# A change to a kernel

A Trainium2 kernel in raw Bass. Each change is traced through the code before it is run; then its result is given, and at the end why.

## The inputs

From the reference program:

~~~python
kernel_name = 'mk_vit_tower_postln_d1_tok_img768_r4_eac02f'
~~~

The reference program's inputs, by name, type and shape:

~~~text
x: float32 [16, 96, 96, 3]
L0_tok_W: float32 [768, 192]
L0_tok_b: float32 [192]
L0_attn_w_qkv: float32 [2304, 192]
L0_attn_w_out: float32 [192, 768]
L0_attn_b_out: float32 [192]
L0_attn_scale: float32 [12]
L0_ffn_Wr: float32 [192, 8]
L0_ffn_br: float32 [8]
L0_ffn_Wgu: float32 [8, 192, 384]
L0_ffn_bgu: float32 [8, 384]
L0_ffn_Wd: float32 [8, 192, 192]
L0_ffn_bd: float32 [8, 192]
~~~

## The kernel

This version passes the check below. Parts that the changes do not touch are left out, as marked.

~~~python
import math
import concourse.bass as bass
from concourse import mybir
from contextlib import ExitStack
D = 192
DA, DB = 128, 64
PD, NC = 768, 6
B, SEQ = 16, 36
T = B * SEQ
TH = T // 2
H, DH = 12, 64
NP = H // 2
E, FI = 8, 192
NPAIR = E // 2
NT = 3 * NPAIR
IMG = 3
GRP = IMG * SEQ
SIZES = [GRP] * (B // IMG) + [SEQ * (B % IMG)] * (B % IMG > 0)
GU_ORDER = [3, 0, 1, 2]
OFFS = [GRP * g for g in range(len(SIZES))]
NG = len(SIZES)
BANK = 512
HB = 4
NB = H // HB
LN_EPS, NORM_EPS = 1e-5, 1e-8
ALPHA, LIMIT = 1.702, 7.0
MASKED = -2.0 ** 126
C_TOKB, C_SCALE, C_BR, C_BGU, C_IOTA, C_WR, C_BD = 0, 2, 8, 16, 40, 48, 64
C_SMALL = C_BD + D
BOUT_ROW = 64
STG = 4
STGW = 768
XW = T + 2 * 128
TD = 96
ND = T // TD
def vit_layer(nc, xT, w_tok, w_qkv_a, w_qkv_b, w_out, w_gu_a, w_gu_b, w_down, small, out):
    f32, f32r, bf16, u32 = mybir.dt.float32, mybir.dt.float32r, mybir.dt.bfloat16, mybir.dt.uint32
    ALU = mybir.AluOpType
    ACT = mybir.ActivationFunctionType
    X = mybir.AxisListType.X
    ctx = ExitStack()
    with ctx:
        def sb(name, shape, dt=f32):
            return ctx.enter_context(nc.sbuf_tensor(name, shape, dt))
        def sem(name):
            return ctx.enter_context(nc.semaphore(name))
        def f(ap):
            return ap.bitcast(f32)
        reg_a = sb("reg_a", [128, 15696], f32r)
# ... lines 50 to 55 left out
        minus_r = sb("minus_r", [128, 128], f32r)
        fold_r = sb("fold_r", [128, 128], f32r)
        small_hi = sb("small_hi", [128, 16 + D], f32r)
        small_lo = sb("small_lo", [128, 16 + D], f32r)
        filler = sb("filler", [128, BANK], bf16)
        mask_l = sb("mask_l", [128, GRP], bf16)
        mask_r = sb("mask_r", [128, HB * GRP], bf16)
        xw = reg_a[:, 0:NC * 2 * XW].rearrange("p (s k n) -> p s k n", s=NC, k=2)
        V = reg_a[:, 0:NG * 2 * PD].rearrange("p (g k n) -> p g k n", g=NG, k=2)
        Q = reg_a[:, 9216:9216 + 2 * NP * GRP].rearrange("p (k m n) -> p k m n", k=2, m=NP)
        K = reg_a[:, 10512:10512 + 4 * NP * GRP].rearrange("p (k m a n) -> p k m a n", k=2, m=NP, a=2)
        PT = reg_a[:, 13104:13104 + 2 * H * GRP].rearrange("p (k n) -> p k n", k=2)
        acts = reg_a[:, 0:2 * NT * T].rearrange("p (a c k n) -> p a c k n", a=2, c=NT, k=2)
        wqkv = reg_b[:, 0:4 * 3 * PD].rearrange("p (s c k n) -> p s c k n", s=3, c=2, k=2)
        wgu = reg_b[:, :].rearrange("p (s c k n) -> p s c k n", s=NPAIR, c=2, k=2)
        wout = reg_c[:, 0:2 * NC * D].rearrange("p (s k c n) -> p s k c n", s=2, k=2, c=3)
        hT = reg_c[:, 2304:2304 + 3 * T].rearrange("p (k n) -> p k n", k=3)
        oT = reg_c[:, 4032:4032 + 2 * NP * GRP].rearrange("p (k m n) -> p k m n", k=2, m=NP)
        wd = reg_c[:, 0:2 * NT * D].rearrange("p (s k c n) -> p s k c n", s=4, k=2, c=3)
        stage = sb("stage", [128, STG, STGW])
        reg_q = sb("reg_q", [128, 12 * T])
        qk_raw = reg_q[:, :].rearrange("p (m n) -> p m n", m=12)
# ... lines 78 to 80 left out
        Pr = sb("Pr", [128, 2, H * GRP])
# ... lines 82 to 89 left out
        ident = sb("ident", [128, 128])
# ... lines 91 to 110 left out
        ps = ctx.enter_context(nc.psum_tensor("ps", [128, 8, BANK], f32))
        def halves(bank):
            return ps[:, bank:bank + 2, 0:TH]
        def two(ap):
            return ap.rearrange("p (a n) -> p a n", a=2)
        s_stage = [sem(f"s_stage{i}") for i in range(STG)]
        s_xst = [sem(f"s_xst{i}") for i in range(NC)]
        s_small = sem("s_small")
        s_out = [sem(f"s_out{i}") for i in range(2)]
        (s_filler, s_fill, s_sel, s_const, s_smprep, s_smhi, s_smlo, s_xhi, s_xlo, s_whi, s_wlo, s_w6lo, s_tok, s_hthi, s_htlo,
         s_qk, s_raw, s_sq, s_ssq, s_ssk, s_sshi, s_sslo, s_nsum, s_nsqrt, s_nln, s_r, s_v, s_vhi, s_vlo,
         s_qn, s_kn, s_kn0, s_klo0, s_eps0, s_rec0, s_r0, s_qhi, s_qlo, s_khi, s_klo, s_s, s_mx, s_sub, s_e, s_rinv, s_p, s_pt, s_pthi, s_ptlo, s_pv,
         s_ohi, s_olo, s_op, s_st, s_mv, s_ve, s_rstd, s_h1, s_ht1, s_h1hi, s_h1lo, s_rt, s_lg, s_top, s_ti,
         s_gap, s_egap, s_rs, s_p1, s_p2, s_sel2, s_w2, s_wt, s_wthi, s_wtlo, s_gu, s_g, s_sig, s_glu, s_wbc,
         s_glw, s_u, s_act, s_ahi, s_alo, s_dn, s_zst, s_zmv, s_zve, s_zrstd, s_res) = [
            sem(n) for n in (
                "s_filler s_fill s_sel s_const s_smprep s_smhi s_smlo s_xhi s_xlo s_whi s_wlo s_w6lo s_tok s_hthi s_htlo "
                "s_qk s_raw s_sq s_ssq s_ssk s_sshi s_sslo s_nsum s_nsqrt s_nln s_r s_v s_vhi s_vlo "
                "s_qn s_kn s_kn0 s_klo0 s_eps0 s_rec0 s_r0 s_qhi s_qlo s_khi s_klo s_s s_mx s_sub s_e s_rinv s_p s_pt s_pthi s_ptlo s_pv "
                "s_ohi s_olo s_op s_st s_mv s_ve s_rstd s_h1 s_ht1 s_h1hi s_h1lo s_rt s_lg s_top s_ti "
                "s_gap s_egap s_rs s_p1 s_p2 s_sel2 s_w2 s_wt s_wthi s_wtlo s_gu s_g s_sig s_glu s_wbc "
                "s_glw s_u s_act s_ahi s_alo s_dn s_zst s_zmv s_zve s_zrstd s_res").split()]
        pieces = []
        for c in range(NC):
            pieces.append(([(xT[c], 0, 128, 0, T), (w_tok[c], 0, 128, T, 256)], XW, xstage[:, c], xw[:, c]))
        def add_weight(loads, n, dst):
            pieces.append((loads, n, stage[:, (len(pieces) - NC) % STG, 0:n], dst))
        for s in range(3):
# ... lines 139 to 147 left out
        P_QKV, P_OUT = NC, NC + 6
        P_GU = P_OUT + 2
        P_DN = P_GU + 2 * NPAIR
# ... lines 151 to 153 left out
        def arrival(k):
            return (s_xst[k] if k < NC else s_stage[(k - NC) % STG]), arrived[k]
        def w_ready(k):
            return k - NC
# ... lines 158 to 160 left out
        def slot_read(use):
            n = uses.index(use)
            if n < 4:
                return None
            kind, j = uses[n - 4]
            return {"qk": s_raw, "sum": s_nsqrt, "v": s_vlo}[kind], j + 1
        def down_bank(j):
            return 3 + j if j < ND // 2 else j - ND // 2
        def gu_bank(a, c, u):
            return 6 + u if a == 1 and c % 2 and u < 2 else u
# ... lines 171 to 186 left out
                sp.wait_ge(s_out[i], 16 * (ND // 2))
        @block.gpsimd
        def _(pool):
            nc.gpsimd.memset(filler[:, :], 0.0).then_inc(s_filler, 1)
            for t, value in ((ident[:, :], 0.0), (fold_f, 0.0), (onehot_f, 0.0), (mask_lf, 0.0), (half[:, :], -0.5),
                             (euler[:, :], math.e)):
                nc.gpsimd.memset(t, value).then_inc(s_fill, 1)
            nc.gpsimd.memset(mask_rf, MASKED).then_inc(s_fill, 1)
            pool.wait_ge(s_fill, 7)
            nc.gpsimd.memset(f(K[64:128, :, :, 0]), 0.0).then_inc(s_fill, 1)
            pool.wait_ge(s_fill, 8)
            nc.gpsimd.memset(f(K[0:64, :, :, 1]), 0.0).then_inc(s_fill, 1)
            pool.wait_ge(s_fill, 9)
            def fill(ap, base, pattern, value, n):
                pool.wait_ge(s_sel, n)
                nc.gpsimd.affine_select(out=ap, in_=ap, compare_op=ALU.not_equal, fill=value, base=base,
                                        pattern=pattern, channel_multiplier=1).then_inc(s_sel, 1)
            nc.gpsimd.affine_select(out=ident[:, :], in_=ident[:, :], compare_op=ALU.not_equal, fill=1.0, base=0,
                                    pattern=[[-1, 128]], channel_multiplier=1).then_inc(s_sel, 1)
            fold3 = fold_f.rearrange("p (a n) -> p a n", a=2)
            fill(fold3, 0, [[0, 2], [-1, 64]], 1.0, 1)
            fill(fold3, -64, [[0, 2], [-1, 64]], 1.0, 2)
# ... lines 209 to 212 left out
            def w_lo(k):
                _, n, place, dst = pieces[k]
                pool.wait_ge(*arrival(k))
                pool.wait_ge(s_whi, w_ready(k) + 1)
                if P_GU + 2 <= k:
                    pool.wait_ge(s_v, NG)
                if P_DN <= k:
                    pool.wait_ge(s_op, NG)
                nc.gpsimd.tensor_tensor(dst[:, 1, :], place, f(dst[:, 0, :]), ALU.subtract).then_inc(s_wlo, 1)
            for k in range(P_QKV + 1, P_QKV + 6):
                w_lo(k)
            for m in range(7, 12):
                pool.wait_ge(s_sq, m + 1)
                if m > 7:
                    pool.wait_ge(s_ssk, m - 7)
                nc.gpsimd.tensor_tensor(ss[:, 1], ss[:, 1], sq[:, m % 2], ALU.add).then_inc(s_ssk, 1)
            for k in range(P_OUT, P_GU + 2):
                w_lo(k)
            def k_norm(g):
                n, o = SIZES[g], OFFS[g]
                kk = qk_raw[:, NP:2 * NP, o:o + n]
                if g == 1:
                    pool.wait_ge(s_r, 2)
                    pool.wait_ge(s_raw, 12)
                nc.gpsimd.tensor_tensor(kk, kk, rnorm[:, 1:2, o:o + n].to_broadcast([128, NP, n]),
                                        ALU.mult).then_inc(s_kn, 1)
            def k_lo(g):
                n, o = SIZES[g], OFFS[g]
                pool.wait_ge(s_kn, g)
                pool.wait_ge(s_khi, 2 * (g + 1))
                pool.wait_ge(s_s, g)
                for a in range(2):
                    r = slice(64 * a, 64 * a + 64)
                    if a == 1:
                        pool.wait_ge(s_klo, 2 * g - 1)
                    nc.gpsimd.tensor_tensor(K[r, 1, :, a, 0:n], qk_raw[r, NP:2 * NP, o:o + n], f(K[r, 0, :, a, 0:n]),
                                            ALU.subtract).then_inc(s_klo, 1)
                pool.wait_ge(s_klo, 2 * g)
            def probs(g):
                n = SIZES[g]
                pool.wait_ge(s_rinv, g + 1)
                pool.wait_ge(s_e, H * (g + 1))
                pp = Pr[0:n, g % 2, 0:H * n].rearrange("p (h j) -> p h j", h=H)
                nc.gpsimd.tensor_tensor(pp, pp, rinv[0:n, :].unsqueeze(2).to_broadcast([n, H, n]),
                                        ALU.mult).then_inc(s_p, 1)
            def root(g, n, ve, done):
                pool.wait_ge(ve, g + 1)
                nc.gpsimd.tensor_tensor(rstd[0:n, :], var_e[0:n, :], half[0:n, :], ALU.pow).then_inc(done, 1)
            def gap_exp(g):
                n = SIZES[g]
                pool.wait_ge(s_gap, g + 1)
                nc.gpsimd.tensor_tensor(rt[0:n, 3:4], euler[0:n, :], rt[0:n, 2:3], ALU.pow).then_inc(s_egap, 1)
            def expert(a, c):
                u = NT * a + c
                t = tmp[:, u % 4]
                pool.wait_ge(s_g, u + 1)
                pool.wait_ge(s_sig, u + 1)
                nc.gpsimd.tensor_tensor(t[:, 1], t[:, 0], t[:, 1], ALU.mult).then_inc(s_glu, 1)
                pool.wait_ge(s_wbc, u + 1)
                pool.wait_ge(s_glu, u + 1)
                nc.gpsimd.tensor_tensor(t[:, 1], t[:, 1], t[:, 2], ALU.mult).then_inc(s_glw, 1)
            for i in range(-1, 19):
                for c in {7: (1,), 8: (3,), 11: (7,), 14: (9,)}.get(i, ()):
                    expert(0, c)
                for c in {6: (3,)}.get(i, ()):
                    w_lo(P_GU + 2 + c)
                if 0 <= i < NG - 1:
                    k_lo(i + 1)
                for c in {18: (11,)}.get(i, ()):
                    expert(0, c)
                for c in {5: (1,)}.get(i, ()):
                    w_lo(P_GU + 2 + c)
                if 3 <= i < NG + 3:
                    gap_exp(i - 3)
                for c in {4: (0,), 5: (2,), 7: (4,)}.get(i, ()):
                    w_lo(P_GU + 2 + c)
                for c in {8: (4, 5), 10: (6,), 11: (8,), 14: (10,)}.get(i, ()):
# ... lines 290 to 308 left out
        def _(act):
            def w_hi(k):
                _, n, place, dst = pieces[k]
                act.wait_ge(*arrival(k))
                if k >= P_DN:
                    act.wait_ge(s_op, NG)
                elif k >= P_GU + 2:
                    act.wait_ge(s_v, NG)
                nc.scalar.activation(dst[:, 0, :], place, ACT.Copy).then_inc(s_xhi if k < NC else s_whi, 1)
            w_hi(0)
            act.wait_ge(s_small, 16)
            nc.scalar.activation(small_hi[:, :], sm[:, C_WR:C_SMALL], ACT.Copy).then_inc(s_smhi, 1)
            for c in range(1, NC):
                w_hi(c)
# ... lines 323 to 328 left out
            def root(t):
                act.wait_ge(s_nsum, t + 1)
                nc.scalar.activation(two(rnorm[:, t]), halves(slot["sum", t]), ACT.Sqrt).then_inc(s_nsqrt, 1)
            def ss_hi(t):
                act.wait_ge(s_ssk if t else s_ssq, 5)
                nc.scalar.activation(ss_r[:, t, 0], ss[:, t], ACT.Copy).then_inc(s_sshi, 1)
            act.wait_ge(s_const, 1)
            w_next = P_QKV + 2
            for m in range(12):
# ... lines 338 to 340 left out
                if m % 6 >= 3:
                    act.wait_ge(s_ssk if m >= 6 else s_ssq, m % 6 - 2)
                dst = ss[:, m // 6] if m % 6 == 0 else sq[:, m % 2]
                if m in (7, 8):
# ... lines 345 to 350 left out
            def v_hi(g):
                n = SIZES[g]
                act.wait_ge(s_v, g + 1)
                nc.scalar.activation(V[0:n, g, 0].rearrange("p (a n) -> p a n", a=2),
                                     ps[0:n, slot["v", g]:slot["v", g] + 2, 0:PD // 2], ACT.Copy).then_inc(s_vhi, 1)
            def norm_ln(t):
                act.wait_ge(s_nsqrt, t + 1)
                nc.scalar.activation(rnorm[:, t, GRP:T], rnorm[:, t, GRP:T], ACT.Ln, bias=small_eps[:, :]).then_inc(s_nln, 1)
            def norm_exp(t):
                act.wait_ge(s_nln, t + 1)
                nc.scalar.activation(rnorm[:, t, GRP:T], rnorm[:, t, GRP:T], ACT.Exp, scale=-0.5).then_inc(s_r, 1)
            def k_hi(g):
                n, o = SIZES[g], OFFS[g]
                if g == 0:
                    act.wait_ge(s_kn0, 1)
                else:
                    act.wait_ge(s_kn, g)
                    act.wait_ge(s_s, g)
                for a in range(2):
                    r = slice(64 * a, 64 * a + 64)
                    nc.scalar.activation(K[r, 0, :, a, 0:n], qk_raw[r, NP:2 * NP, o:o + n], ACT.Copy).then_inc(s_khi, 1)
            def q_hi(g):
                n, o = SIZES[g], OFFS[g]
                act.wait_ge(s_qn, g + 1)
                if g >= 1:
                    act.wait_ge(s_s, g)
                nc.scalar.activation(Q[:, 0, :, 0:n], qk_raw[:, 0:NP, o:o + n], ACT.Copy).then_inc(s_qhi, 1)
            def o_hi(g):
                n = SIZES[g]
                act.wait_ge(s_pv, g + 1)
                if g >= 1:
                    act.wait_ge(s_op, g)
                for a in range(2):
                    nc.scalar.activation(oT[64 * a:64 * a + 64, 0, :, 0:n].rearrange("p (b m) n -> p b m n", b=NB),
                                         ps[64 * a:64 * a + 64, 3:6, 0:HB * n].rearrange(
                                             "p b (m a n) -> p b m a n", m=2, a=2)[:, :, :, a], ACT.Copy)\
                        .then_inc(s_ohi, 1)
            def pt_hi(g):
                n = SIZES[g]
                act.wait_ge(s_pt, g + 1)
                if g >= 1:
                    act.wait_ge(s_pv, g)
                for b in range(NB):
                    nc.scalar.activation(PT[0:n, 0, b * HB * n:(b + 1) * HB * n], ps[0:n, 3 + b, 0:HB * n],
                                         ACT.Copy).then_inc(s_pthi, 1)
            def h1_hi(g):
                n, o = SIZES[g], OFFS[g]
                act.wait_ge(s_ht1, g + 1)
                nc.scalar.activation(h1T[:, 0:2, o:o + n], ps[:, 7, 0:2 * n].rearrange("p (k n) -> p k n", k=2),
                                     ACT.Copy).then_inc(s_h1hi, 1)
            def exps(g):
                n = SIZES[g]
                act.wait_ge(s_sub, g + 1)
                if g >= 1:
                    if g >= 2:
                        act.wait_ge(s_pt, g - 1)
                    act.wait_ge(s_rinv, g)
                for h in range(H):
                    nc.scalar.activation(Pr[0:n, g % 2, h * n:(h + 1) * n], ps[0:n, h // HB, (h % HB) * n:(h % HB + 1) * n],
                                         ACT.Exp, accum_out=psum_e[0:n, h:h + 1])\
                        .then_inc(s_e, 1)
            def w_hi_t(g):
                n, o = SIZES[g], OFFS[g]
                act.wait_ge(s_wt, g + 1)
                nc.scalar.activation(w2T[:, o:o + n], ps[0:40, 7, 256:256 + n], ACT.Copy).then_inc(s_wthi, 1)
            def expert(a, c):
                u = NT * a + c
                t = tmp[:, u % 4]
                act.wait_ge(s_g, u + 1)
                if u >= 4:
                    act.wait_ge(s_act, u - 3)
                nc.scalar.activation(t[:, 1], t[:, 0], ACT.Sigmoid, scale=ALPHA).then_inc(s_sig, 1)
                act.wait_ge(s_gu, 3 * u + 3)
                nc.scalar.activation(t[:, 2], ps[:, gu_bank(a, c, 2), 0:TH], ACT.Copy).then_inc(s_wbc, 1)
                if u >= 1:
                    act_hi(u - 1)
            def act_hi(u):
                act.wait_ge(s_act, u + 1)
                if u == NT:
                    act.wait_ge(s_pv, NG)
                nc.scalar.activation(acts[:, u // NT, u % NT, 0], tmp[:, u % 4, 4], ACT.Copy).then_inc(s_ahi, 1)
            def first_root(t):
                act.wait_ge(s_rec0, t + 1)
                nc.scalar.activation(rnorm[:, t, 0:GRP], rnorm[:, t, 0:GRP], ACT.Sqrt).then_inc(s_r0, 1)
            ss_hi(1)
            first_root(0)
            v_hi(0)
            v_hi(1)
            root(1)
            q_hi(0)
            first_root(1)
            v_hi(2)
            k_hi(0)
            v_hi(3)
            norm_ln(0)
            norm_ln(1)
            norm_exp(0)
            norm_exp(1)
            v_hi(4)
            v_hi(5)
            for i in range(0, 18):
                for c in {9: (3,), 13: (8,), 14: (10,)}.get(i, ()):
# ... lines 453 to 456 left out
                    exps(i - 1)
                for c in {7: (0,)}.get(i, ()):
                    expert(0, c)
                if 2 <= i < NG + 2:
                    o_hi(i - 2)
                for c in {8: (2,), 10: (5, 6), 17: (11,)}.get(i, ()):
                    expert(0, c)
                for c in {3: (0,), 5: (2, 3), 6: (4,), 8: (5,)}.get(i, ()):
                    w_hi(P_GU + 2 + c)
                if i < NG - 1:
                    k_hi(i + 1)
                if i < NG - 1:
                    q_hi(i + 1)
                for c in {9: (4,), 13: (9,)}.get(i, ()):
                    expert(0, c)
                if 4 <= i < NG + 4:
                    w_hi_t(i - 4)
                for c in {11: (7,)}.get(i, ()):
                    expert(0, c)
                if 1 <= i < NG + 1:
                    pt_hi(i - 1)
                if 3 <= i < NG + 3:
# ... lines 479 to 488 left out
        def _(dve):
            def x_lo(c):
                _, n, place, dst = pieces[c]
                dve.wait_ge(*arrival(c))
                dve.wait_ge(s_xhi if c < NC else s_whi, c + 1 if c < NC else 1)
                nc.vector.tensor_tensor(dst[:, 1, :], place, f(dst[:, 0, :]), ALU.subtract)\
                    .then_inc(s_xlo if c < NC else s_w6lo, 1)
            x_lo(0)
            dve.wait_ge(s_small, 16)
            nc.vector.reciprocal(inv_scale[:, :], sm[:, C_SCALE:C_SCALE + NP]).then_inc(s_smprep, 1)
            nc.vector.tensor_scalar_add(bup1[:, :], sm[:, C_BGU:C_BGU + 2 * NT].rearrange(
                "p (s u k) -> p s u k", s=NPAIR, u=2)[:, :, 1], 1.0).then_inc(s_smprep, 1)
            dve.wait_ge(s_smhi, 1)
            nc.vector.tensor_tensor(small_lo[:, :], sm[:, C_WR:C_SMALL], f(small_hi[:, :]),
                                    ALU.subtract).then_inc(s_smlo, 1)
            nc.vector.memset(small_eps[:, :], NORM_EPS)
            nc.vector.memset(w2[:, :], 0.0)
# ... lines 506 to 508 left out
            nc.vector.scalar_tensor_tensor(out=two(hT[:, 2]), in0=halves(4), scalar=sm[:, C_TOKB:C_TOKB + 1],
                                           in1=two(f(hT[:, 0])), op0=ALU.add, op1=ALU.subtract).then_inc(s_htlo, 1)
            dve.wait_ge(s_hthi, 2)
            up = slice(64, 128)
            nc.vector.scalar_tensor_tensor(out=two(hT[up, 1]), in0=ps[up, 6:8, 0:TH],
                                           scalar=sm[up, C_TOKB + 1:C_TOKB + 2], in1=two(f(hT[up, 1])),
                                           op0=ALU.add, op1=ALU.subtract).then_inc(s_htlo, 1)
            dve.wait_ge(s_sel, 7)
            nc.vector.tensor_copy(ident_r[:, :], ident[:, :])
# ... lines 518 to 522 left out
            def ss_lo(t):
                dve.wait_ge(s_sshi, t + 1)
                nc.vector.tensor_tensor(ss_r[:, t, 1], ss[:, t], f(ss_r[:, t, 0]), ALU.subtract).then_inc(s_sslo, 1)
            dve.wait_ge(s_smprep, 1)
            for m in range(12):
# ... lines 528 to 531 left out
                else:
                    nc.vector.tensor_copy(two(qk_raw[:, m]), halves(slot["qk", m])).then_inc(s_raw, 1)
                if 1 <= m < NP:
                    if m > 1:
# ... lines 536 to 540 left out
            def v_lo(g):
                n = SIZES[g]
                dve.wait_ge(s_vhi, g + 1)
                nc.vector.tensor_tensor(V[0:n, g, 1].rearrange("p (a n) -> p a n", a=2),
                                        ps[0:n, slot["v", g]:slot["v", g] + 2, 0:PD // 2],
                                        f(V[0:n, g, 0]).rearrange("p (a n) -> p a n", a=2),
                                        ALU.subtract).then_inc(s_vlo, 1)
            def q_norm(g):
                n, o = SIZES[g], OFFS[g]
                qq = qk_raw[:, 0:NP, o:o + n]
                if g == 0:
                    dve.wait_ge(s_r0, 1)
                    dve.wait_ge(s_raw, NP)
                elif g == 1:
                    dve.wait_ge(s_r, 1)
                nc.vector.tensor_tensor(qq, qq, rnorm[:, 0:1, o:o + n].to_broadcast([128, NP, n]),
                                        ALU.mult).then_inc(s_qn, 1)
            def q_split(g):
                n, o = SIZES[g], OFFS[g]
                qq = qk_raw[:, 0:NP, o:o + n]
                dve.wait_ge(s_qhi, g + 1)
                nc.vector.tensor_tensor(Q[:, 1, :, 0:n], qq, f(Q[:, 0, :, 0:n]),
                                        ALU.subtract).then_inc(s_qlo, 1)
            def row_max(g):
                n = SIZES[g]
                dve.wait_ge(s_s, g + 1)
                nc.vector.reduce_max(mx_r[0:n, :], ps[0:n, 0:NB, 0:HB * n].rearrange("p b (h j) -> p b h j", h=HB),
                                     X).then_inc(s_mx, 1)
            def sum_recip(g):
                n = SIZES[g]
                dve.wait_ge(s_e, H * (g + 1))
                if g >= 1:
                    dve.wait_ge(s_p, g)
                nc.vector.reciprocal(rinv[0:n, :], psum_e[0:n, :]).then_inc(s_rinv, 1)
            def o_lo(g):
                n = SIZES[g]
                for a in range(2):
                    dve.wait_ge(s_ohi, 2 * (g + 1))
                    r = slice(64 * a, 64 * a + 64)
                    nc.vector.tensor_tensor(oT[r, 1, :, 0:n].rearrange("p (b m) n -> p b m n", b=NB),
                                            ps[r, 3:6, 0:HB * n].rearrange("p b (m a n) -> p b m a n", m=2, a=2)[:, :, :, a],
                                            f(oT[r, 0, :, 0:n]).rearrange("p (b m) n -> p b m n", b=NB),
                                            ALU.subtract).then_inc(s_olo, 1)
            def pt_lo(g):
                n = SIZES[g]
                for b in range(NB):
                    dve.wait_ge(s_pthi, NB * g + b + 1)
                    cols = slice(b * HB * n, (b + 1) * HB * n)
                    nc.vector.tensor_tensor(PT[0:n, 1, cols], ps[0:n, 3 + b, 0:HB * n], f(PT[0:n, 0, cols]),
                                            ALU.subtract).then_inc(s_ptlo, 1)
            def h1_lo(g):
                n, o = SIZES[g], OFFS[g]
                dve.wait_ge(s_h1hi, g + 1)
                nc.vector.tensor_tensor(h1T[:, 2, o:o + n], ps[:, 7, 0:n], f(h1T[:, 0, o:o + n]),
                                        ALU.subtract).then_inc(s_h1lo, 1)
                nc.vector.tensor_tensor(h1T[up, 1, o:o + n], ps[up, 7, n:2 * n], f(h1T[up, 1, o:o + n]),
                                        ALU.subtract).then_inc(s_h1lo, 1)
            def w_lo_t(g):
                n, o = SIZES[g], OFFS[g]
                dve.wait_ge(s_wthi, g + 1)
                nc.vector.tensor_tensor(w2T[32:40, o:o + n], ps[32:40, 7, 256:256 + n], f(w2T[32:40, o:o + n]),
                                        ALU.subtract).then_inc(s_wtlo, 1)
            def statistics(g, src, st_done, mv_done, ve_done):
                n = src.shape[0]
                nc.vector.bn_stats(stats[0:n, :], src).then_inc(st_done, 1)
                dve.wait_ge(st_done, g + 1)
                nc.vector.bn_aggr(mv[0:n, :], stats[0:n, :]).then_inc(mv_done, 1)
                dve.wait_ge(mv_done, g + 1)
                nc.vector.tensor_scalar_add(var_e[0:n, :], mv[0:n, 1:2], LN_EPS).then_inc(ve_done, 1)
            def ln1_stats(g):
                n = SIZES[g]
                dve.wait_ge(s_op, g + 1)
                if g >= 1:
                    dve.wait_ge(s_h1, 2 * g)
                statistics(g, ps[0:n, 6, 0:D], s_st, s_mv, s_ve)
            def ln1(g):
                n = SIZES[g]
                dve.wait_ge(s_rstd, g + 1)
                if g >= 2:
                    dve.wait_ge(s_ht1, g - 1)
                for dst, src in ((slice(0, D), slice(0, D)), (slice(D, 256), slice(DA, D))):
                    nc.vector.tensor_scalar(h1[0:n, g % 2, dst], ps[0:n, 6, src], mv[0:n, 0:1], rstd[0:n, 0:1],
                                            ALU.subtract, ALU.mult).then_inc(s_h1, 1)
            def router_top(g):
                n = SIZES[g]
                dve.wait_ge(s_rt, g + 1)
                nc.vector.tensor_tensor(lg[0:n, :], ps[0:n, 7, 384:392], sm[0:n, C_BR:C_BR + 8],
                                        ALU.add).then_inc(s_lg, 1)
                dve.wait_ge(s_lg, g + 1)
                nc.vector.max(top[0:n, :], lg[0:n, :]).then_inc(s_top, 1)
                dve.wait_ge(s_top, g + 1)
                nc.vector.tensor_tensor(rt[0:n, 2:3], top[0:n, 1:2], top[0:n, 0:1], ALU.subtract).then_inc(s_gap, 1)
                nc.vector.max_index(top_i[0:n, :], top[0:n, :], lg[0:n, :]).then_inc(s_ti, 1)
                dve.wait_ge(s_ti, 3 * g + 1)
                nc.vector.tensor_copy(rt[0:n, 0:2], top_i[0:n, 0:2]).then_inc(s_ti, 1)
# ... lines 636 to 655 left out
            def expert_in(a, c):
                u = NT * a + c
                s, k = divmod(c, 3)
                t = tmp[:, u % 4]
                cg = C_BGU + 6 * s + k
                dve.wait_ge(s_gu, 3 * u + 1)
                if u >= 4:
                    dve.wait_ge(s_alo, u - 3)
                nc.vector.tensor_scalar(t[:, 0], ps[:, gu_bank(a, c, 0), 0:TH], sm[:, cg:cg + 1], LIMIT,
                                        ALU.add, ALU.min).then_inc(s_g, 1)
                dve.wait_ge(s_gu, 3 * u + 2)
                nc.vector.tensor_scalar(t[:, 3], ps[:, gu_bank(a, c, 1), 0:TH], bup1[:, c:c + 1], LIMIT + 1,
                                        ALU.add, ALU.min).then_inc(s_u, 1)
                if u >= 1:
                    expert_act(u - 1)
                if u >= 2:
                    expert_lo(u - 2)
            def expert_act(u):
                t = tmp[:, u % 4]
                dve.wait_ge(s_glw, u + 1)
                dve.wait_ge(s_u, u + 1)
                nc.vector.scalar_tensor_tensor(out=t[:, 4], in0=t[:, 3], scalar=1.0 - LIMIT, in1=t[:, 1],
                                               op0=ALU.max, op1=ALU.mult).then_inc(s_act, 1)
            def expert_lo(u):
                dve.wait_ge(s_ahi, u + 1)
                a, c = divmod(u, NT)
                nc.vector.tensor_tensor(acts[:, a, c, 1], tmp[:, u % 4, 4], f(acts[:, a, c, 0]),
                                        ALU.subtract).then_inc(s_alo, 1)
            def ln2(j):
                tile = ps[0:TD, down_bank(j), 0:D]
                dve.wait_ge(s_dn, j + 1)
                statistics(j, tile, s_zst, s_zmv, s_zve)
                dve.wait_ge(s_zrstd, j + 1)
                if j >= 2:
                    dve.wait_ge(s_out[j % 2], 16 * (j // 2))
                nc.vector.tensor_scalar(res[0:TD, j % 2, :], tile, mv[0:TD, 0:1], rstd[0:TD, 0:1],
                                        ALU.subtract, ALU.mult).then_inc(s_res, 1)
            def first_norm(t):
                dve.wait_ge(s_nsqrt, t + 1)
                nc.vector.tensor_scalar_add(rnorm[:, t, 0:GRP], rnorm[:, t, 0:GRP], NORM_EPS).then_inc(s_eps0, 1)
                dve.wait_ge(s_eps0, t + 1)
                nc.vector.reciprocal(rnorm[:, t, 0:GRP], rnorm[:, t, 0:GRP]).then_inc(s_rec0, 1)
            def first_k():
                kk = qk_raw[:, NP:2 * NP, 0:GRP]
                dve.wait_ge(s_r0, 2)
                dve.wait_ge(s_raw, 12)
                nc.vector.tensor_tensor(kk, kk, rnorm[:, 1:2, 0:GRP].to_broadcast([128, NP, GRP]),
                                        ALU.mult).then_inc(s_kn0, 1)
            def first_k_lo():
                for a in range(2):
                    dve.wait_ge(s_khi, a + 1)
                    r = slice(64 * a, 64 * a + 64)
                    nc.vector.tensor_tensor(K[r, 1, :, a, 0:GRP], qk_raw[r, NP:2 * NP, 0:GRP], f(K[r, 0, :, a, 0:GRP]),
                                            ALU.subtract).then_inc(s_klo0, 1)
            first_norm(0)
            q_norm(0)
            v_lo(0)
            v_lo(1)
            first_norm(1)
            first_k()
            v_lo(2)
            q_split(0)
            first_k_lo()
            for g in range(3, NG):
                v_lo(g)
            for i in range(-2, 14):
                for c in {12: (7, 8)}.get(i, ()):
                    expert_in(0, c)
                if 0 <= i < NG:
                    row_max(i)
                for c in {12: (9, 10)}.get(i, ()):
                    expert_in(0, c)
# ... lines 728 to 736 left out
                    pt_lo(i - 1)
                for c in {8: (3,)}.get(i, ()):
                    expert_in(0, c)
                if 3 <= i < NG + 3:
                    h1_lo(i - 3)
                for c in {13: (11,)}.get(i, ()):
                    expert_in(0, c)
                if 3 <= i < NG + 3:
                    router_top(i - 3)
                if 0 <= i < NG - 1:
                    q_split(i + 1)
                for c in {6: (0,), 8: (4,)}.get(i, ()):
                    expert_in(0, c)
                if i < NG - 3:
                    q_norm(i + 3)
                if 2 <= i < NG + 2:
                    ln1_stats(i - 2)
                for c in {7: (2,)}.get(i, ()):
                    expert_in(0, c)
                if 3 <= i < NG + 3:
# ... lines 757 to 771 left out
        def _(pe):
            mm = nc.tensor.matmul
            def keep_warm(n):
                for _ in range(n):
                    mm(ps[:, 3, :], filler[:, 0:128], filler[:, :], start=True, stop=True)
            pe.wait_ge(s_filler, 1)
            keep_warm(14)
            for c in range(NC):
                pe.wait_ge(s_xlo, c + 1)
                hi, lo = xw[:, c, 0], xw[:, c, 1]
                for t in range(2):
                    for wx, px in ((hi, hi), (hi, lo), (lo, hi)):
                        for a in range(2):
                            last = mm(ps[:, 4 + 2 * t + a, 0:TH], wx[:, T + 128 * t:T + 128 * t + 128],
                                      px[:, TH * a:TH * a + TH], start=(c == 0 and wx is hi and px is hi),
                                      stop=(c == NC - 1 and wx is lo))
                    last.then_inc(s_tok, 1)
            def wide(bank, w_a, w_b, x, a, first=False):
                cols = slice(TH * a, TH * a + TH)
                out_ap = ps[:, bank, 0:TH]
# ... lines 792 to 800 left out
            def norm_sum(t):
                pe.wait_ge(s_const, 1)
                pe.wait_ge(s_sslo, t + 1)
                pe.wait_ge(*slot_read(("sum", t)))
                for a in range(2):
                    for k in range(2):
                        last = mm(ps[:, slot["sum", t] + a, 0:TH], fold_r[:, :], ss_r[:, t, k, TH * a:TH * a + TH],
                                  start=(k == 0), stop=(k == 1))
                last.then_inc(s_nsum, 1)
            keep_warm(6)
            pe.wait_ge(s_hthi, 1)
            for m in range(12):
# ... lines 813 to 819 left out
                for a in range(2):
                    last = wide(slot["qk", m] + a, lambda k: wqkv[:, s, 0, k, cols],
                                lambda k: wqkv[:, s, 1, k, cols], hT, a, m == 0 and a == 0)
                last.then_inc(s_qk, 1)
                if m == 10:
                    norm_sum(0)
            def v_proj(g):
                n, o = SIZES[g], OFFS[g]
                if g == 0:
                    pe.wait_ge(s_wlo, w_ready(P_QKV + 5))
                pe.wait_ge(*slot_read(("v", g)))
                tok = slice(o, o + n)
                for a in range(2):
                    cols = slice(PD // 2 * a, PD // 2 * (a + 1))
                    out_ap = ps[0:n, slot["v", g] + a, 0:PD // 2]
                    mm(out_ap, hT[:, 0, tok], wqkv[:, 2, 0, 0, cols], start=True, stop=False)
                    mm(out_ap, hT[:, 0, tok], wqkv[:, 2, 0, 1, cols], start=False, stop=False)
                    mm(out_ap, hT[:, 2, tok], wqkv[:, 2, 0, 0, cols], start=False, stop=False)
                    mm(out_ap, hT[:, 1, tok], wqkv[:, 2, 1, 0, cols], start=False, stop=False)
                    last = mm(out_ap, hT[:, 1, tok], wqkv[:, 2, 1, 1, cols], start=False, stop=True)
                last.then_inc(s_v, 1)
            for g in range(3):
                v_proj(g)
            norm_sum(1)
            v_proj(3)
            def scores(g):
                n = SIZES[g]
                pe.wait_ge(s_qlo, g + 1)
                if g == 0:
                    pe.wait_ge(s_klo0, 2)
                    pe.wait_ge(s_nsqrt, 2)
                else:
                    pe.wait_ge(s_klo, 2 * g)
                for b in range(NB):
                    if g == 0 and b == 2:
                        pe.wait_ge(s_vlo, 4)
                    if g >= 1:
                        pe.wait_ge(s_e, H * (g - 1) + HB * (b + 1))
                    mm(ps[0:n, b, 0:HB * n], mask_l[:, 0:n],
                       mask_r[:, :].rearrange("p (h j) -> p h j", h=HB)[:, :, 0:n], start=True, stop=False,
                       skip_group_check=True)
                    for j in range(2):
                        m = 2 * b + j
                        for qp, kp in ((0, 0), (0, 1), (1, 0)):
                            last = mm(ps[0:n, b, 2 * n * j:2 * n * (j + 1)], Q[:, qp, m, 0:n], K[:, kp, m, :, 0:n],
                                      start=False, stop=False, skip_group_check=True)
                last.then_inc(s_s, 1)
            def subtract_max(g):
                n = SIZES[g]
                pe.wait_ge(s_mx, g + 1)
                for b in range(NB):
                    last = mm(ps[0:n, b, 0:HB * n], minus_r[0:n, 0:n],
                              mx_r[0:n, HB * b:HB * b + HB].unsqueeze(2).to_broadcast([n, HB, n]),
                              start=False, stop=True, skip_group_check=True)
                last.then_inc(s_sub, 1)
            def p_transpose(g):
                n = SIZES[g]
                if g == 0:
                    pe.wait_ge(s_vlo, NG)
                if g >= 1:
                    pe.wait_ge(s_olo, 2 * g)
                keep_warm(3)
                pe.wait_ge(s_p, g + 1)
                for h in range(H):
                    last = nc.tensor.transpose(ps[0:n, 3 + h // HB, (h % HB) * n:(h % HB + 1) * n],
                                               Pr[0:n, g % 2, h * n:(h + 1) * n], ident[0:n, 0:n])
                last.then_inc(s_pt, 1)
            def weighted(g):
                n = SIZES[g]
                for p in range(NP):
                    b = p // 2
                    pe.wait_ge(s_ptlo, NB * g + b + 1)
                    pe.wait_ge(s_vlo, g + 1)
                    out_ap = ps[:, 3 + b, (p % 2) * 2 * n:(p % 2 + 1) * 2 * n]
                    for vp, pp in ((0, 0), (0, 1), (1, 0)):
                        last = mm(out_ap, V[0:n, g, vp, 128 * p:128 * p + 128], PT[0:n, pp, 2 * p * n:2 * (p + 1) * n],
                                  start=(vp == 0 and pp == 0), stop=(vp == 1))
                last.then_inc(s_pv, 1)
            def project(g):
                n, o = SIZES[g], OFFS[g]
# ... lines 900 to 910 left out
                mm(ps[0:n, 6, 0:D], pick, small_lo[:, 16:16 + D], start=False, stop=False)
                residual(ps[0:n, 6], hT, tok, True).then_inc(s_op, 1)
            def residual(bank, x, tok, stop):
                mm(bank[:, 0:DA], x[:, 0, tok], ident_r[:, :], start=False, stop=False)
                mm(bank[:, 0:DA], x[:, 2, tok], ident_r[:, :], start=False, stop=False)
                return mm(bank[:, DA:D], x[:, 1, tok], fold_r[:, 0:DB], start=False, stop=stop)
            def h1_transpose(g):
                n = SIZES[g]
                pe.wait_ge(s_h1, 2 * (g + 1))
                if g >= 1:
                    pe.wait_ge(s_wtlo, g)
                for k in range(2):
                    last = nc.tensor.transpose(ps[:, 7, k * n:(k + 1) * n], h1[0:n, g % 2, 128 * k:128 * k + 128],
                                               ident[0:n, 0:n])
                last.then_inc(s_ht1, 1)
            def logits(g):
                n, o = SIZES[g], OFFS[g]
# ... lines 928 to 936 left out
            def w_transpose(g):
                n = SIZES[g]
                pe.wait_ge(s_w2, 2 * (g + 1))
                nc.tensor.transpose(ps[0:40, 7, 256:256 + n], w2[0:n, :], ident[0:n, 0:n]).then_inc(s_wt, 1)
            def expert(a, c):
                n = NT * a + c
                s, k = divmod(c, 3)
                if n == 0:
                    pe.wait_ge(s_e, H * NG)
                if c == 0:
                    pe.wait_ge(s_wtlo, 3 if a == 0 else NG)
                if a == 0:
                    pe.wait_ge(s_wlo, w_ready(P_GU + 2 * GU_ORDER.index(s) + 1))
                for u in range(3):
                    back = 2 if u < 2 and n >= NT + 2 else 1
                    if n == NT + 1 and u < 2:
                        pe.wait_ge(s_h1, 2 * NG)
                    elif n >= back:
                        pe.wait_ge((s_g, s_u, s_wbc)[u], n - back + 1)
                    bank = gu_bank(a, c, u)
                    if u < 2:
                        cols = slice(384 * u + 128 * k, 384 * u + 128 * k + 128)
                        last = wide(bank, lambda j: wgu[:, s, 0, j, cols], lambda j: wgu[:, s, 1, j, cols], h1T, a)
                    else:
                        first = 256 * s + (0, 128, 64)[k]
                        w = onehot[:, :, :].rearrange("p e n -> p (e n)")[:, first:first + 128]
                        last = mm(ps[:, bank, 0:TH], w, w2T[:, TH * a:TH * a + TH], start=True, stop=True)
                    last.then_inc(s_gu, 1)
            def down_bias(j):
                tok = slice(TD * j, TD * j + TD)
                bank = ps[0:TD, down_bank(j)]
                mm(bank[:, 0:D], w2T[:, tok], small_hi[0:40, 16:16 + D], start=True, stop=False)
                mm(bank[:, 0:D], w2T[:, tok], small_lo[0:40, 16:16 + D], start=False, stop=False)
                residual(bank, h1T, tok, False)
            def down(j, c):
                a, jj = divmod(j, ND // 2)
                tok = slice(TD * jj, TD * jj + TD)
                pe.wait_ge(s_alo, NT * a + c + 1)
                pe.wait_ge(s_wlo, w_ready(P_DN + c // 3))
                for ap_, wp in ((0, 0), (0, 1), (1, 0)):
                    last = mm(ps[0:TD, down_bank(j), 0:D], acts[:, a, c, ap_, tok], wd[:, c // 3, wp, c % 3],
                              start=False, stop=(c == NT - 1 and ap_ == 1))
                return last
# ... lines 980 to 1030 left out
def kernel(x, L0_tok_W, L0_tok_b, L0_attn_w_qkv, L0_attn_w_out, L0_attn_b_out, L0_attn_scale, L0_ffn_Wr, L0_ffn_br,
# ... lines 1032 to 1035 left out
    def arr(a):
        return np.asarray(a)
# ... lines 1038 to 1044 left out
    def tiles(a):
        lead = a.shape[0]
        a = a.reshape(lead, NPAIR, 2, 2, FI)
        full = a[..., :DA].transpose(0, 1, 3, 2, 4).reshape(lead, NPAIR, 2, 2 * DA)
        rest = a[..., DA:].transpose(0, 1, 3, 2, 4).reshape(lead, NPAIR, 2, 2 * DB)
        return np.concatenate([full, rest], axis=3).reshape(lead, NPAIR, 6 * 128)
# ... lines 1051 to 1071 left out
    for name, a in ins.items():
        arrays[name] = np.ascontiguousarray(a)
        aps.append(nc.dram_tensor(name, a.shape, mybir.dt.float32, kind="ExternalInput").ap())
    out = nc.dram_tensor("out", (T, D), mybir.dt.float32, kind="ExternalOutput").ap()
# ... lines 1076 to 1079 left out
~~~

## The check

Each version is built for the chip and then run in the instruction-level simulator with its race detector on. The run must end, and the outputs must be finite and agree with the reference within bounds. A version can fail by a data race, a semaphore race, a deadlock, NaN or inf, wrong values, a read of memory that it has not written, or a refusal by the build. The simulator fills memory that was never written with NaN and refuses most reads of bytes that still belong to an earlier tile.

## Change 1, to the kernel above

~~~diff
--- before.py
+++ after.py
@@ -22,6 +22,8 @@
 BANK = 512
 HB = 4
 NB = H // HB
+PLACE = [0, 2, 4, 6, 1, 3, 5, 7, 8, 10, 9, 11]
+ISSUE = [8, 10, 1, 0, 3, 2, 5, 4, 7, 6, 9, 11]
 LN_EPS, NORM_EPS = 1e-5, 1e-8
 ALPHA, LIMIT = 1.702, 7.0
 MASKED = -2.0 ** 126
@@ -62,8 +64,6 @@
         mask_r = sb("mask_r", [128, HB * GRP], bf16)
         xw = reg_a[:, 0:NC * 2 * XW].rearrange("p (s k n) -> p s k n", s=NC, k=2)
         V = reg_a[:, 0:NG * 2 * PD].rearrange("p (g k n) -> p g k n", g=NG, k=2)
-        Q = reg_a[:, 9216:9216 + 2 * NP * GRP].rearrange("p (k m n) -> p k m n", k=2, m=NP)
-        K = reg_a[:, 10512:10512 + 4 * NP * GRP].rearrange("p (k m a n) -> p k m a n", k=2, m=NP, a=2)
         PT = reg_a[:, 13104:13104 + 2 * H * GRP].rearrange("p (k n) -> p k n", k=2)
         acts = reg_a[:, 0:2 * NT * T].rearrange("p (a c k n) -> p a c k n", a=2, c=NT, k=2)
         wqkv = reg_b[:, 0:4 * 3 * PD].rearrange("p (s c k n) -> p s c k n", s=3, c=2, k=2)
@@ -119,14 +119,14 @@
         s_out = [sem(f"s_out{i}") for i in range(2)]
         (s_filler, s_fill, s_sel, s_const, s_smprep, s_smhi, s_smlo, s_xhi, s_xlo, s_whi, s_wlo, s_w6lo, s_tok, s_hthi, s_htlo,
          s_qk, s_raw, s_sq, s_ssq, s_ssk, s_sshi, s_sslo, s_nsum, s_nsqrt, s_nln, s_r, s_v, s_vhi, s_vlo,
-         s_qn, s_kn, s_kn0, s_klo0, s_eps0, s_rec0, s_r0, s_qhi, s_qlo, s_khi, s_klo, s_s, s_mx, s_sub, s_e, s_rinv, s_p, s_pt, s_pthi, s_ptlo, s_pv,
+         s_qn, s_kn, s_kn0, s_eps0, s_rec0, s_r0, s_s, s_mx, s_sub, s_e, s_rinv, s_p, s_pt, s_pthi, s_ptlo, s_pv,
          s_ohi, s_olo, s_op, s_st, s_mv, s_ve, s_rstd, s_h1, s_ht1, s_h1hi, s_h1lo, s_rt, s_lg, s_top, s_ti,
          s_gap, s_egap, s_rs, s_p1, s_p2, s_sel2, s_w2, s_wt, s_wthi, s_wtlo, s_gu, s_g, s_sig, s_glu, s_wbc,
          s_glw, s_u, s_act, s_ahi, s_alo, s_dn, s_zst, s_zmv, s_zve, s_zrstd, s_res) = [
             sem(n) for n in (
                 "s_filler s_fill s_sel s_const s_smprep s_smhi s_smlo s_xhi s_xlo s_whi s_wlo s_w6lo s_tok s_hthi s_htlo "
                 "s_qk s_raw s_sq s_ssq s_ssk s_sshi s_sslo s_nsum s_nsqrt s_nln s_r s_v s_vhi s_vlo "
-                "s_qn s_kn s_kn0 s_klo0 s_eps0 s_rec0 s_r0 s_qhi s_qlo s_khi s_klo s_s s_mx s_sub s_e s_rinv s_p s_pt s_pthi s_ptlo s_pv "
+                "s_qn s_kn s_kn0 s_eps0 s_rec0 s_r0 s_s s_mx s_sub s_e s_rinv s_p s_pt s_pthi s_ptlo s_pv "
                 "s_ohi s_olo s_op s_st s_mv s_ve s_rstd s_h1 s_ht1 s_h1hi s_h1lo s_rt s_lg s_top s_ti "
                 "s_gap s_egap s_rs s_p1 s_p2 s_sel2 s_w2 s_wt s_wthi s_wtlo s_gu s_g s_sig s_glu s_wbc "
                 "s_glw s_u s_act s_ahi s_alo s_dn s_zst s_zmv s_zve s_zrstd s_res").split()]
@@ -193,10 +193,6 @@
                 nc.gpsimd.memset(t, value).then_inc(s_fill, 1)
             nc.gpsimd.memset(mask_rf, MASKED).then_inc(s_fill, 1)
             pool.wait_ge(s_fill, 7)
-            nc.gpsimd.memset(f(K[64:128, :, :, 0]), 0.0).then_inc(s_fill, 1)
-            pool.wait_ge(s_fill, 8)
-            nc.gpsimd.memset(f(K[0:64, :, :, 1]), 0.0).then_inc(s_fill, 1)
-            pool.wait_ge(s_fill, 9)
             def fill(ap, base, pattern, value, n):
                 pool.wait_ge(s_sel, n)
                 nc.gpsimd.affine_select(out=ap, in_=ap, compare_op=ALU.not_equal, fill=value, base=base,
@@ -236,18 +232,6 @@
                     pool.wait_ge(s_raw, 12)
                 nc.gpsimd.tensor_tensor(kk, kk, rnorm[:, 1:2, o:o + n].to_broadcast([128, NP, n]),
                                         ALU.mult).then_inc(s_kn, 1)
-            def k_lo(g):
-                n, o = SIZES[g], OFFS[g]
-                pool.wait_ge(s_kn, g)
-                pool.wait_ge(s_khi, 2 * (g + 1))
-                pool.wait_ge(s_s, g)
-                for a in range(2):
-                    r = slice(64 * a, 64 * a + 64)
-                    if a == 1:
-                        pool.wait_ge(s_klo, 2 * g - 1)
-                    nc.gpsimd.tensor_tensor(K[r, 1, :, a, 0:n], qk_raw[r, NP:2 * NP, o:o + n], f(K[r, 0, :, a, 0:n]),
-                                            ALU.subtract).then_inc(s_klo, 1)
-                pool.wait_ge(s_klo, 2 * g)
             def probs(g):
                 n = SIZES[g]
                 pool.wait_ge(s_rinv, g + 1)
@@ -276,8 +260,6 @@
                     expert(0, c)
                 for c in {6: (3,)}.get(i, ()):
                     w_lo(P_GU + 2 + c)
-                if 0 <= i < NG - 1:
-                    k_lo(i + 1)
                 for c in {18: (11,)}.get(i, ()):
                     expert(0, c)
                 for c in {5: (1,)}.get(i, ()):
@@ -359,22 +341,6 @@
             def norm_exp(t):
                 act.wait_ge(s_nln, t + 1)
                 nc.scalar.activation(rnorm[:, t, GRP:T], rnorm[:, t, GRP:T], ACT.Exp, scale=-0.5).then_inc(s_r, 1)
-            def k_hi(g):
-                n, o = SIZES[g], OFFS[g]
-                if g == 0:
-                    act.wait_ge(s_kn0, 1)
-                else:
-                    act.wait_ge(s_kn, g)
-                    act.wait_ge(s_s, g)
-                for a in range(2):
-                    r = slice(64 * a, 64 * a + 64)
-                    nc.scalar.activation(K[r, 0, :, a, 0:n], qk_raw[r, NP:2 * NP, o:o + n], ACT.Copy).then_inc(s_khi, 1)
-            def q_hi(g):
-                n, o = SIZES[g], OFFS[g]
-                act.wait_ge(s_qn, g + 1)
-                if g >= 1:
-                    act.wait_ge(s_s, g)
-                nc.scalar.activation(Q[:, 0, :, 0:n], qk_raw[:, 0:NP, o:o + n], ACT.Copy).then_inc(s_qhi, 1)
             def o_hi(g):
                 n = SIZES[g]
                 act.wait_ge(s_pv, g + 1)
@@ -437,10 +403,8 @@
             v_hi(0)
             v_hi(1)
             root(1)
-            q_hi(0)
             first_root(1)
             v_hi(2)
-            k_hi(0)
             v_hi(3)
             norm_ln(0)
             norm_ln(1)
@@ -463,10 +427,6 @@
                     expert(0, c)
                 for c in {3: (0,), 5: (2, 3), 6: (4,), 8: (5,)}.get(i, ()):
                     w_hi(P_GU + 2 + c)
-                if i < NG - 1:
-                    k_hi(i + 1)
-                if i < NG - 1:
-                    q_hi(i + 1)
                 for c in {9: (4,), 13: (9,)}.get(i, ()):
                     expert(0, c)
                 if 4 <= i < NG + 4:
@@ -555,12 +515,6 @@
                     dve.wait_ge(s_r, 1)
                 nc.vector.tensor_tensor(qq, qq, rnorm[:, 0:1, o:o + n].to_broadcast([128, NP, n]),
                                         ALU.mult).then_inc(s_qn, 1)
-            def q_split(g):
-                n, o = SIZES[g], OFFS[g]
-                qq = qk_raw[:, 0:NP, o:o + n]
-                dve.wait_ge(s_qhi, g + 1)
-                nc.vector.tensor_tensor(Q[:, 1, :, 0:n], qq, f(Q[:, 0, :, 0:n]),
-                                        ALU.subtract).then_inc(s_qlo, 1)
             def row_max(g):
                 n = SIZES[g]
                 dve.wait_ge(s_s, g + 1)
@@ -701,12 +655,6 @@
                 dve.wait_ge(s_raw, 12)
                 nc.vector.tensor_tensor(kk, kk, rnorm[:, 1:2, 0:GRP].to_broadcast([128, NP, GRP]),
                                         ALU.mult).then_inc(s_kn0, 1)
-            def first_k_lo():
-                for a in range(2):
-                    dve.wait_ge(s_khi, a + 1)
-                    r = slice(64 * a, 64 * a + 64)
-                    nc.vector.tensor_tensor(K[r, 1, :, a, 0:GRP], qk_raw[r, NP:2 * NP, 0:GRP], f(K[r, 0, :, a, 0:GRP]),
-                                            ALU.subtract).then_inc(s_klo0, 1)
             first_norm(0)
             q_norm(0)
             v_lo(0)
@@ -714,8 +662,6 @@
             first_norm(1)
             first_k()
             v_lo(2)
-            q_split(0)
-            first_k_lo()
             for g in range(3, NG):
                 v_lo(g)
             for i in range(-2, 14):
@@ -743,8 +689,6 @@
                     expert_in(0, c)
                 if 3 <= i < NG + 3:
                     router_top(i - 3)
-                if 0 <= i < NG - 1:
-                    q_split(i + 1)
                 for c in {6: (0,), 8: (4,)}.get(i, ()):
                     expert_in(0, c)
                 if i < NG - 3:
@@ -844,12 +788,9 @@
             v_proj(3)
             def scores(g):
                 n = SIZES[g]
-                pe.wait_ge(s_qlo, g + 1)
+                o = OFFS[g]
                 if g == 0:
-                    pe.wait_ge(s_klo0, 2)
                     pe.wait_ge(s_nsqrt, 2)
-                else:
-                    pe.wait_ge(s_klo, 2 * g)
                 for b in range(NB):
                     if g == 0 and b == 2:
                         pe.wait_ge(s_vlo, 4)
@@ -858,11 +799,16 @@
                     mm(ps[0:n, b, 0:HB * n], mask_l[:, 0:n],
                        mask_r[:, :].rearrange("p (h j) -> p h j", h=HB)[:, :, 0:n], start=True, stop=False,
                        skip_group_check=True)
-                    for j in range(2):
-                        m = 2 * b + j
-                        for qp, kp in ((0, 0), (0, 1), (1, 0)):
-                            last = mm(ps[0:n, b, 2 * n * j:2 * n * (j + 1)], Q[:, qp, m, 0:n], K[:, kp, m, :, 0:n],
-                                      start=False, stop=False, skip_group_check=True)
+                pe.wait_ge(s_qn, g + 1)
+                if g == 0:
+                    pe.wait_ge(s_kn0, 1)
+                else:
+                    pe.wait_ge(s_kn, g)
+                for h in ISSUE:
+                    b, j = divmod(PLACE.index(h), HB)
+                    r = slice(64 * (h % 2), 64 * (h % 2) + 64)
+                    last = mm(ps[0:n, b, j * n:(j + 1) * n], qk_raw[r, h // 2, o:o + n], qk_raw[r, NP + h // 2, o:o + n],
+                              start=False, stop=False, skip_group_check=True)
                 last.then_inc(s_s, 1)
             def subtract_max(g):
                 n = SIZES[g]
@@ -881,8 +827,9 @@
                 keep_warm(3)
                 pe.wait_ge(s_p, g + 1)
                 for h in range(H):
+                    j = PLACE.index(h)
                     last = nc.tensor.transpose(ps[0:n, 3 + h // HB, (h % HB) * n:(h % HB + 1) * n],
-                                               Pr[0:n, g % 2, h * n:(h + 1) * n], ident[0:n, 0:n])
+                                               Pr[0:n, g % 2, j * n:(j + 1) * n], ident[0:n, 0:n])
                 last.then_inc(s_pt, 1)
             def weighted(g):
                 n = SIZES[g]
~~~

### Trace

1. The diff, in order.
 - Constants: adds `PLACE` and `ISSUE`, two orders of the 12 heads.
 - Buffers: drops the views `Q` and `K` of `reg_a` (columns 9216 to 13104).
 - Semaphores: drops `s_klo0, s_qhi, s_qlo, s_khi, s_klo` from both lists.
 - Pool: drops two memsets of `K`, the waits for `s_fill` 8 and 9, and `k_lo` with its call.
 - ACT: drops `k_hi`, `q_hi` and their calls.
 - DVE: drops `q_split`, `first_k_lo` and their calls.
 - PE `scores`: banks 0 to 2 get the three mask matmuls, then waits on `s_qn` and `s_kn0` or `s_kn`, then 12 matmuls straight from `qk_raw` on 64 partitions each.
 - PE `p_transpose`: reads `Pr` at `j = PLACE.index(h)`.

2. Names. Both semaphore lists lose the same five names in the same place, so the unpacking still matches. Every printed user of `Q`, `K` and the five semaphores is removed. Line 209-212, 290-308 and the others left out are unchanged; whether one waits for `s_fill` above 7 cannot be seen. The printed waits on it end at 7, met by six looped memsets plus `mask_rf`.

3. Head mapping. `PLACE` is a permutation of 0..11: positions 0-3 hold heads 0,2,4,6 (bank 0), 4-7 hold 1,3,5,7 (bank 1), 8-11 hold 8,10,9,11 (bank 2). `ISSUE` also holds each head once. Head 1: index 4, `divmod` gives bank 1, j 0, partitions 64-127, row `h // 2` = 0. Head 11: index 11, bank 2, j 3, partitions 64-127, row 5. The old code paired K slot a with partitions 64a, so head 2m+a on half a of row m is the same contraction, without the zero half.

4. Does position order survive to the probabilities? `row_max` writes the maximum of position p at `mx_r` p; `subtract_max` takes `mx_r[HB*b:...]` for bank b. `exps` puts position p in `Pr` p and its sum in `psum_e` p; `probs` scales by `rinv` p. All stay by position. `p_transpose` reads position `PLACE.index(h)` and writes place h, bank `3 + h // HB`. `weighted` then sees natural order, as V needs. Head 9: read at position 10, written to bank 5 place 1. Correct.

5. Operands. `qk_raw` is a view of `reg_q`, made with the default f32; both operands are f32, [64, n] each, starting at partition 0 or 64, with output [n, n] at most 108 columns. For n = 108, four heads take 432 columns of one 512-column bank. The Trainium skill (TensorE) has the row tile follow from the SBUF start partition at 0/32/64/96, so 64 is legal. The values are full fp32, no less precise than the three-term split.

6. Do the accumulation flags hold? The mask matmul with `start=True` covers `0:HB * n` of each bank: 432 columns for g 0-4, 144 for g = 5. It sets the bits for n output rows; each head then adds once with `start=False`. No second start comes in that bank, so order within `ISSUE` does not change the sums.

7. Two row tiles in one bank? The Trainium skill's PSUM page says that two TensorE writes from different row tiles into one bank × quadrant can collide. Bank 0 gets only row-0 heads, bank 1 only row-64 heads, bank 2 gets 8,10 from row 0 and 9,11 from row 64. Issued: 8,10,1,0,3,2,5,4,7,6,9,11. Between 10 and 9 stand 0,2,4,6 on the same row tile as 10. Matmuls start and complete in program order, and 6 cannot start on that tile until 4, 2, 0 and 10 have streamed; 9 starts after 6. So 10 and 9 are apart by three whole matmuls plus. Heads 1 and 0, which may overlap, are in banks 1 and 0. The mask uses all 128 rows, so it shares rows with whichever follows. At g = 5 `subtract_max` contracts over 36 partitions on the low rows, while head 11 used high rows in bank 2; `pe.wait_ge(s_mx, g + 1)` stands between, and `s_mx` follows `s_s`, attached to head 11. Closed.

8. Banks at g = 0. The earlier waits on `s_qlo` and `s_klo0` are gone before the mask writes. Who last read banks 0,1? The slot table is left out; `slot_read` uses rotate by four. With uses qk0-10, sum0, qk11, v0-2, sum1, v3, index 16 is sum1, closed by `s_nsqrt` 2, and index 17 is v3 in banks 2,3, closed by `s_vlo` 4 before b = 2. If the table starts at pair 0 this closes both; the two kept waits fit only that reading.

9. Does the wait for `s_vlo` 4 still get met? DVE: `first_norm(0)`, `q_norm(0)`, `v_lo(0)`, `v_lo(1)`, `first_norm(1)` (needs `s_nsqrt` 2), `first_k` (needs `s_r0` 2), `v_lo(2)`, `v_lo(3)`. ACT: `root(1)`, `first_root(1)`, `v_hi(2)`, `v_hi(3)`. `first_root(1)` needs `s_rec0` 2 from `first_norm(1)`, which needs `root(1)`, already before it. No cycle.

10. Mask operands at g = 0. Are `mask_l` and `mask_r` ordered before PE's earlier read? PE waited for `s_const` and, in `norm_sum(1)`, for `s_sslo` 2, which DVE raises after `dve.wait_ge(s_sel, 7)` and its set-up. The exact writer lines are left out; both Pool up to `s_sel` 7 and early DVE work are covered.

11. RAW on `qk_raw`. g = 0: `s_qn` 1 is raised by `q_norm(0)`, `s_kn0` 1 by `first_k`, which itself waited `s_raw` 12. g = 1: `s_qn` 2 and `s_kn` 1; `k_norm(1)` is the first to raise `s_kn`, so s_kn = g matches group g. g = 5: `s_qn` 6, `s_kn` 5. `q_norm(i+3)` runs for i = -2..2, giving groups 1..5: six increments in all. Each writes its own token columns, so a norm of group g+1 does not touch what PE reads for g.

12. WAR on `qk_raw`. PE now reads `reg_q` later than the splits did. If `tmp` lies in `reg_q` (the lines are left out), its first writer `expert_in` waits `s_gu`, raised by PE's `expert(0,0)` after `s_e` reaches 72, hence after `scores(5)`. Closed for that case.

13. Banks for g ≥ 1. Before mask b PE waits `s_e >= 12(g-1)+4(b+1)`: g = 1 gives 4, 8, 12. `exps` reads place by place, so bank b is free. By the heads, 12 are met. Bank 2's heads 8,10 go first but come after all three masks, hence after every exp.

14. Ordering carried by removed waits. ACT: `exps(g)` keeps `s_sub`, `s_pt` g-1 and `s_rinv` g. `psum_e`, `Pr` and PT (`s_pv` in `pt_hi`) need nothing of `k_hi` or `q_hi`. Pool: `probs`, `root`, `gap_exp`, `w_lo` have their own waits. `mx_r`: `row_max(g)` waits `s_s` g+1, after `subtract_max(g-1)`. Early acts over V: ACT's `o_hi(5)` at i = 7 needs `s_pv` 6, ahead of `act_hi` calls in later experts, the first with u ≥ 1.

15. Weighing. No fault was met. The riskiest new access is head 9 from row tile 64 into bank 2 after heads 8 and 10 from row tile 0; `ISSUE = [8, 10, 1, 0, 3, 2, 5, 4, 7, 6, 9, 11]` closes it. Remaining doubt lies in the left-out aliases of `reg_q` and the slot table. The forecast is a pass.

Verdict before the run: it passes the check (chance of passing: 82 in 100).

### Result

The version failed with a data race.

~~~text
PsumBankConflict: PSUM bank conflict (core 0): PE WRITE(ps) and the earlier PE WRITE(ps) both use PSUM bank 2, partitions 0-31, and nothing orders them: the earlier instruction is PE instruction #285 and engine PE is only synchronized with PE instructions through #260. PSUM collision: two Tensor Engine matmuls from different row tiles (stationary operands at SBUF partitions 0 and 64, tiling mode 64x128) write the same PSUM bank quadrant (partitions 0-107 and 0-107) without ordering. The PE array runs different row tiles of one tiling mode concurrently; on trn2 this is NRT error 1004 (PSUM_COLLISION) at 4 or more fp32 columns per matmul and silently wrong sums at 1-2 columns.
Prior Instruction I-1963 :  PE Matmult out=[dt.float32@ps_set+1132:[[4096, 108], [1, 108]]] in=[dt.float32@reg_q_set+6336:[[6912, 64], [1, 108]], dt.float32@reg_q_set+2880:[[6912, 64], [1, 108]]] start_tensor_calc=False stop_tensor_calc=False tile_size=(64, 128) tile_position=(0, 0) 
Current Instruction I-1972 :  PE Matmult out=[dt.float32@ps_set+1240:[[4096, 108], [1, 108]]] in=[dt.float32@reg_q_set+448128:[[6912, 64], [1, 108]], dt.float32@reg_q_set+444672:[[6912, 64], [1, 108]]] start_tensor_calc=False stop_tensor_calc=False tile_size=(64, 128) tile_position=(64, 0) 
~~~

## Trying a fix

The message names two PE writes to bank 2, row tiles 0 and 64. Prior I-1963 writes `ps` column 1132 = 2 * 512 + 108: position 9, head 10. Current I-1972 writes 1240 = 1024 + 216: position 10, head 9, from partition 64. `PLACE` puts 8 and 10 beside 9 and 11, and `ISSUE` merely places seven other heads between 10 and 9. Step 7 took that distance for ordering; different row tiles run concurrently, and no wait separates them. Banks 0 and 1 hold one row tile each. Twelve heads, six per parity, in three banks of four make one mixed bank unavoidable, so reordering cannot help. The repair must make PE see head 10 complete before head 9. Matmuls complete in program order, so that covers head 8, and head 11 follows head 9.

~~~diff
--- before.py
+++ after.py
@@ -120,5 +120,5 @@
         (s_filler, s_fill, s_sel, s_const, s_smprep, s_smhi, s_smlo, s_xhi, s_xlo, s_whi, s_wlo, s_w6lo, s_tok, s_hthi, s_htlo,
          s_qk, s_raw, s_sq, s_ssq, s_ssk, s_sshi, s_sslo, s_nsum, s_nsqrt, s_nln, s_r, s_v, s_vhi, s_vlo,
-         s_qn, s_kn, s_kn0, s_eps0, s_rec0, s_r0, s_s, s_mx, s_sub, s_e, s_rinv, s_p, s_pt, s_pthi, s_ptlo, s_pv,
+         s_qn, s_kn, s_kn0, s_eps0, s_rec0, s_r0, s_row, s_s, s_mx, s_sub, s_e, s_rinv, s_p, s_pt, s_pthi, s_ptlo, s_pv,
          s_ohi, s_olo, s_op, s_st, s_mv, s_ve, s_rstd, s_h1, s_ht1, s_h1hi, s_h1lo, s_rt, s_lg, s_top, s_ti,
          s_gap, s_egap, s_rs, s_p1, s_p2, s_sel2, s_w2, s_wt, s_wthi, s_wtlo, s_gu, s_g, s_sig, s_glu, s_wbc,
@@ -127,5 +127,5 @@
                 "s_filler s_fill s_sel s_const s_smprep s_smhi s_smlo s_xhi s_xlo s_whi s_wlo s_w6lo s_tok s_hthi s_htlo "
                 "s_qk s_raw s_sq s_ssq s_ssk s_sshi s_sslo s_nsum s_nsqrt s_nln s_r s_v s_vhi s_vlo "
-                "s_qn s_kn s_kn0 s_eps0 s_rec0 s_r0 s_s s_mx s_sub s_e s_rinv s_p s_pt s_pthi s_ptlo s_pv "
+                "s_qn s_kn s_kn0 s_eps0 s_rec0 s_r0 s_row s_s s_mx s_sub s_e s_rinv s_p s_pt s_pthi s_ptlo s_pv "
                 "s_ohi s_olo s_op s_st s_mv s_ve s_rstd s_h1 s_ht1 s_h1hi s_h1lo s_rt s_lg s_top s_ti "
                 "s_gap s_egap s_rs s_p1 s_p2 s_sel2 s_w2 s_wt s_wthi s_wtlo s_gu s_g s_sig s_glu s_wbc "
@@ -808,6 +808,10 @@
                     b, j = divmod(PLACE.index(h), HB)
                     r = slice(64 * (h % 2), 64 * (h % 2) + 64)
+                    if h == 9:
+                        pe.wait_ge(s_row, g + 1)
                     last = mm(ps[0:n, b, j * n:(j + 1) * n], qk_raw[r, h // 2, o:o + n], qk_raw[r, NP + h // 2, o:o + n],
                               start=False, stop=False, skip_group_check=True)
+                    if h == 10:
+                        last.then_inc(s_row, 1)
                 last.then_inc(s_s, 1)
             def subtract_max(g):
~~~

Head 10 raises `s_row` once per group and PE waits for `g + 1` before head 9, so both low-row writes to bank 2 have completed. Head 10 is issued earlier, so the wait cannot deadlock. The next increment follows this wait in PE order. One semaphore replaces five dropped ones. The matmul for head 11 still raises `s_s`. The remaining risk is a later fault in the left-out aliases of `reg_q`, hidden until now; a pass is likely. Chance of passing: 85 in 100.

The patched version passed the check.

The pass confirms that ordering head 9 after head 10 removes the race, and the check finds no second fault; the patched version was not run on a chip. The patch cures the fault. Head 9, and what PE issues after it, now waits for head 10 to complete. One count in the try is false: "seven other heads between 10 and 9" should be eight, 1, 0, 3, 2, 5, 4, 7 and 6.

## Why change 1 failed

The deciding rule is in the message and on the PSUM page of the Trainium skill: different row tiles of one tiling mode may not write one bank × quadrant at once, and software must synchronize them.

Chip harm is unclear (not run). Four matmuls on row tile 0 separate the pair, so an actual overlap looks unlikely, but that spacing is not a synchronization, which the rule leaves to software. Before the change, `Q[:, qp, m, 0:n]` and `K[:, kp, m, :, 0:n]` used all 128 partitions, so the head matmuls did not run on two row tiles.

The trace in hindsight. Step 7 found the right bank, heads and rule, then closed them with "So 10 and 9 are apart by three whole matmuls plus." It assumed that in-order start and completion plus intervening work on one row tile count as synchronization. The page it cites says that software must ensure synchronization between row tiles; in the failing version the printed loop has no `wait_ge` between `ISSUE` entries. Step 15 then named the exact access and took an issue order as its closing line.

Step 6 says that the mask sets the bits "for n output rows"; the PSUM page has them set on all 32 partitions of each written quadrant. For n = 36 that is 64 partitions. This does no harm, since only n rows are used. Steps 8 and 12 rest partly on guesses about the slot table and `tmp`, so they do not prove those places safe.

To carry over. When matmuls are cut to operands of 64 or 32 partitions, list the row tile of every write to each PSUM bank × quadrant, and where two row tiles of one tiling mode meet require a semaphore wait that shows the earlier write complete or an explicit drain; intervening matmuls in issue order are neither.
